# A change to a kernel

A Trainium2 kernel in raw Bass. Each change is traced through the code before it is run; then its result is given, and at the end why.

## The inputs

From the reference program:

~~~python
kernel_name = 'mk_conv_preact_d2_conv_nchw256_140a3e'
~~~

The reference program's inputs, by name, type and shape:

~~~text
x: float32 [1, 256, 96, 96]
L0_conv_Wq: float32 [256, 256]
L0_conv_bq: float32 [256]
L0_conv_Wk: float32 [256, 256]
L0_conv_bk: float32 [256]
L0_conv_Wv: float32 [256, 256]
L0_conv_bv: float32 [256]
L1_conv_weight_matrix: float32 [2304, 256]
~~~

## The kernel

This version passes the check below.

~~~python
from contextlib import ExitStack
import numpy as np
import concourse.bass as bass
from concourse import mybir
ALU = mybir.AluOpType
ACT = mybir.ActivationFunctionType
AX = mybir.AxisListType
F32 = mybir.dt.float32
F32R = mybir.dt.float32r
BF16 = mybir.dt.bfloat16
U16 = mybir.dt.uint16
P = 128
C, H, W = 256, 96, 96
HALVES = C // P
PIX = H * W
TILES = PIX // P
CHUNK = 512
CHUNKS = PIX // CHUNK
CT = CHUNK // P
PAIRS = CHUNKS // 2
VLEAD = CHUNKS - PAIRS
GROUPS = 32
GC = C // GROUPS
MODS = 8
NB = 25
RC = 3 * P
RT = RC // P
RCH = PIX // RC
TRIPLES = MODS
MEMBERS = RCH // TRIPLES
ROUND = 2.0 ** 23
LOADS = 6
LOADW = PIX // LOADS
EPS = 1e-5
SBLK = 32
SK = 3 * SBLK
NK = 3 * HALVES
POS = 6
WT = 4
CR = 16
TR = CR // WT
CCH = H // CR
CW = CR * W
XR = CR + 2
VS = 3
YS = 20
def frequency_tables():
    def f32r(a):
        b = a.astype(np.float32).view(np.uint32).astype(np.uint64)
        b = (b + 0x7FF + ((b >> 12) & 1)) & 0xFFFFF000
        return b.astype(np.uint32).view(np.float32)
    def bf16_bits(a):
        b = a.astype(np.float32).view(np.uint32).astype(np.uint64)
        return ((b + 0x7FFF + ((b >> 16) & 1)) >> 16).astype(np.uint16)
    def bf16_value(bits):
        return (bits.astype(np.uint32) << 16).view(np.float32).astype(np.float64)
    def basis(n):
        a = 2 * np.pi * np.arange(n) / n
        return np.stack([np.ones(n), np.cos(a), np.sin(a), np.cos(2 * a), np.sin(2 * a)])
    bh, bw = basis(H), basis(W)
    fwd = np.einsum("ih,jw->hwij", bh, bw).reshape(PIX, NB)
    table = np.zeros((PIX, 3, SBLK), np.uint16)
    rest = fwd
    for part in range(3):
        bits = bf16_bits(rest)
        table[:, part, :NB] = bits
        rest = rest - bf16_value(bits)
    forward = np.ascontiguousarray(table.reshape(TILES, P, SK).transpose(1, 0, 2))
    def even(b):
        return np.stack([b[0], 2 * b[1], 2 * b[2], b[3], b[4]])
    def odd(b):
        z = np.zeros_like(b[0])
        return np.stack([z, z, z, -b[4], b[3]])
    eh, ew, oh, ow = even(bh), even(bw), odd(bh), odd(bw)
    prod = lambda a, b: np.einsum("ih,jw->ijhw", a, b).reshape(NB, PIX) / PIX
    inverse = np.zeros((SK, RCH, 2, RC), np.float32)
    for part, g in enumerate((prod(eh, ew) - prod(oh, ow), prod(eh, ow) + prod(oh, ew))):
        hi = f32r(g)
        lo = f32r(g - hi)
        for block, v in enumerate((hi, lo, hi)):
            inverse[block * SBLK:block * SBLK + NB, :, part, :] = v.reshape(NB, RCH, RC)
    return forward, np.ascontiguousarray(inverse)
def small_constants():
    out = np.zeros((P, 2 * P + SK), np.float32)
    out[:, :P] = np.eye(P)
    out[:, P:2 * P] = np.kron(np.eye(P // GC), np.full((GC, GC), 1.0 / GC))
    for a in range(3):
        for b in range(3):
            for r in range(NB):
                out[a * SBLK + r, 2 * P + b * SBLK + r] = 1.0
    return out
def past(value):
    return not isinstance(value, int) or value > 0
def peeled(eng, count, body):
    body(0, True)
    with eng.Fori(1, count) as i:
        body(i, False)
def alternating(eng, body):
    body(0, 0, 0)
    body(1, 1, 0)
    with eng.Fori(1, PAIRS) as j:
        body(2 * j, 0, j)
        body(2 * j + 1, 1, j)
def build(nc, x, wqT, bq, wvT, bv, wconv, forward, inverse, consts, out):
    ctx = ExitStack()
    with ctx:
        def sb(name, shape, dt=F32):
            return ctx.enter_context(nc.sbuf_tensor(name, shape, dt))
        def sem(name):
            return ctx.enter_context(nc.semaphore(name))
        value = sb("value", [P, HALVES, PIX])
        rstd = sb("rstd", [P, 2, HALVES])
        nbias = sb("nbias", [P, 2, HALVES])
        zeros = sb("zeros", [P, HALVES, W])
        front = ExitStack()
        def fb(name, shape, dt=F32):
            return front.enter_context(nc.sbuf_tensor(name, shape, dt))
        with nc.sbuf_tensor("xn", [P, HALVES, PIX], F32) as xn:
            pass
        u_w = sb("u_w", [P, NK, POS, 2, C], F32R)
        region_w = fb("region_w", [P, NK * 3 * C])
        fwd_words = TILES * SK // 2
        fwd_u16 = region_w[:, 0:fwd_words].bitcast(U16)
        fwd_sb = region_w[:, 0:fwd_words].bitcast(BF16)
        raw = region_w[:, 0:NK * 3 * C].rearrange("p (n r o) -> p n r o", n=NK, r=3)
        bq_rows = region_w[:, fwd_words:fwd_words + C]
        bq_rest = region_w[:, fwd_words + C:fwd_words + 2 * C]
        sums_sb = region_w[:, fwd_words + 2 * C:fwd_words + 3 * C]
        scratch = fb("scratch", [P, 5632])
        level = scratch[:, 0:2048].rearrange("p (s a n) -> p s a n", s=2, a=HALVES)
        nearest = scratch[:, 2048:3072].bitcast(BF16).rearrange("p (s a n) -> p s a n", s=2, a=HALVES)
        whole = scratch[:, 3072:4096].bitcast(BF16).rearrange("p (s a n) -> p s a n", s=2, a=HALVES)
        qT = scratch[:, 4096:5120].bitcast(BF16).rearrange("p (s t c) -> p s t c", s=2, t=CT)
        wv_sb = scratch[:, 5120:5632].rearrange("p (a o) -> p a o", a=HALVES)
        table_ring = fb("table_ring", [SK, MEMBERS, 2, RC], F32R)
        sq_re = scratch[:, 0:HALVES * RC]
        sq_im = scratch[:, HALVES * RC:2 * HALVES * RC]
        fq = scratch[:, 2 * HALVES * RC:5 * HALVES * RC].rearrange("p (u a n) -> p u a n", u=MEMBERS, a=HALVES)
        x_ring = scratch[:, 5 * HALVES * RC:5 * HALVES * RC + 3 * RC].rearrange("p (u n) -> p u n", u=3)
        mask_rep = scratch[:, 5 * HALVES * RC + 3 * RC:5 * HALVES * RC + 4 * RC].rearrange(
            "p (d g k) -> p d g k", d=RT, k=MODS)
        w_sum = fb("w_sum", [P, 2, C])
        w_exact = fb("w_exact", [P, 4, C])
        class_max = fb("class_max", [P, MEMBERS, MODS, RT])
        column_max = fb("column_max", [P, MEMBERS * MODS, RT])
        wq_sb = fb("wq_sb", [P, HALVES, C])
        cst = fb("cst", [P, 2 * P + SK])
        ident, group_mean, stacker = cst[:, 0:P], cst[:, P:2 * P], cst[0:SK, 2 * P:2 * P + SK]
        ident_b = fb("ident_b", [P, P], BF16)
        ones_b = fb("ones_b", [SK, P], BF16)
        bq_parts = fb("bq_parts", [SK, C], BF16)
        bq_cast = fb("bq_cast", [SK, C], BF16)
        stacked = fb("stacked", [SK, C], F32R)
        bv_sb = fb("bv_sb", [P, HALVES])
        stats = fb("stats", [P, HALVES, RCH, 6])
        mv = fb("mv", [P, HALVES, 2])
        gn_t = fb("gn_t", [P, 8, HALVES])
        ext = fb("ext", [P, 2, LOADS])
        qz = fb("qz", [P, 6, HALVES])
        front.close()
        v_ring = sb("v_ring", [P, VS, 2, TR, HALVES, W + 2], F32R)
        xc = sb("xc", [P, XR, HALVES, W])
        t_buf = sb("t_buf", [P, 2, TR, HALVES * W])
        v_buf = sb("v_buf", [P, 2, TR, HALVES * W])
        odd_b = sb("odd_b", [P, HALVES, TR, W])
        sum_b = sb("sum_b", [P, HALVES, TR, W])
        psum = ctx.enter_context(nc.psum_tensor("psum", [P, 8, CHUNK], F32))
        qT_ps = psum[:, 0:2].rearrange("p s n -> p (s n)").bitcast(BF16).rearrange(
            "p (s t c) -> p s t c", s=2, t=CT)
        v_ps = psum[:, 4:6]
        sums_ps = psum[:, 6]
        small_ps = psum[:, 7]
        field_ps = psum[:, 0:4, 0:RC].rearrange("p (f a) n -> p f a n", f=2)
        query_ps = psum[:, 4:4 + RT, 0:C]
        mask_ps = psum[:, 7, 0:RC]
        s_x = [[sem(f"x_in{a}_{i}") for i in range(LOADS)] for a in range(HALVES)]
        s_cst, s_wv, s_bias, s_fwd, s_wq = (sem(n) for n in (
            "cst_in", "wv_in", "bias_in", "fwd_in", "wq_in"))
        s_table = [sem(f"table_in{u}") for u in range(MEMBERS)]
        s_xr = [sem(f"x_again{u}") for u in range(3)]
        dve_step = sem("dve_step")
        s_prep, s_bq = sem("prep_done"), sem("bq_parts_step")
        s_ident = sem("bf16_identities")
        s_gps = sem("group_psum")
        s_gin = sem("group_in")
        s_var = sem("variance_ready")
        s_std = sem("std_ready")
        s_norm = sem("norm_ready")
        s_xn = sem("xn_ready")
        s_ext = sem("extrema_ready")
        s_qz = sem("level_scale_ready")
        s_abs, s_level, s_near, s_quant = (sem(n) for n in (
            "abs_ready", "level_ready", "nearest_ready", "quantised"))
        s_T, s_qT, s_dft = sem("transposed"), sem("qT_ready"), sem("sums_added")
        s_v, s_vout = sem("v_product"), sem("v_ready")
        s_ssb, s_stack_ps, s_stack = (sem(n) for n in ("sums_copied", "sums_stacked_psum", "sums_stacked"))
        s_field, s_sq, s_pow, s_fq = (sem(n) for n in (
            "field_ready", "squares_ready", "power_ready", "fq_ready"))
        s_query, s_qmax = sem("query_ready"), sem("query_reduced")
        s_col, s_rep, s_mT = sem("column_max_step"), sem("mask_spread"), sem("mask_transposed")
        s_gain, s_x1, s_stat2 = sem("gained"), sem("x1_ready"), sem("x1_counted")
        s_raw = [sem("raw_in_first"), sem("raw_in_last")]
        s_wexact, s_whi, s_wlo = sem("weight_exact"), sem("weight_hi"), sem("weight_lo")
        s_above = sem("above_ready")
        s_zero, s_halo, s_xc = sem("zeros_ready"), sem("halo_ready"), sem("chunk_rows_ready")
        s_t, s_vt, s_hi, s_lo = (sem(n) for n in ("transform_step", "transformed", "hi_ready", "lo_ready"))
        s_m, s_e, s_sd, s_y = (sem(n) for n in ("product_ready", "product_copied", "sum_diff_ready", "rows_added"))
        s_stored = sem("out_stored")
        block = ctx.enter_context(nc.Block())
        def weight(n, p):
            if p < 4:
                return w_exact[:, p]
            return raw[:, bass.ds(n, 1), (0, 2)[p - 4]].rearrange("p o c -> p (o c)")
        def weight_part(n, p, part):
            return u_w[:, bass.ds(n, 1), p, part].rearrange("p o c -> p (o c)")
        def member(i, j):
            return bass.ds((i + TRIPLES * j) * RC, RC)
        def transformed(p):
            return v_buf[:, p % 2].rearrange("p t (k w) -> p (t k) w", w=W)
        def split_part(p, part):
            return v_ring[:, p % VS, part, :, :, 1:W + 1].rearrange("p t k w -> p (t k) w")
        def product(p, m):
            return psum[:, (HALVES * p + m) % 6, 0:TR * W].rearrange("p (t w) -> p t w", w=W)
        @block.sync
        def _(sp):
            for a in range(HALVES):
                for i in range(LOADS):
                    sp.dma_start(xn[:, a, i * LOADW:(i + 1) * LOADW],
                                 x[a * P:(a + 1) * P, i * LOADW:(i + 1) * LOADW]).then_inc(s_x[a][i], 16)
                if a == 0:
                    sp.dma_start(cst[:, :], consts).then_inc(s_cst, 16)
            sp.dma_start(fwd_u16, forward.rearrange("p t k -> p (t k)")).then_inc(s_fwd, 16)
            sp.dma_start(wv_sb, wvT.rearrange("(a p) o -> p a o", p=P)).then_inc(s_wv, 16)
            sp.dma_start(wq_sb[:, :, :], wqT.rearrange("(a p) o -> p a o", p=P)).then_inc(s_wq, 16)
            sp.dma_start(bv_sb[:, :], bv).then_inc(s_bias, 16)
            sp.wait_ge(s_prep, 3)
            for r in range(3):
                sp.dma_start(bq_rows[r * SBLK:r * SBLK + 1, :], bq.rearrange("(a n) -> a n", a=1)
                             ).then_inc(s_bias, 16)
            for n in range(NK):
                used = -(-(n + 1) * 3 * C // (CT * SK // 2))
                if used > CHUNKS:
                    sp.wait_ge(s_bq, 8)
                    sp.wait_ge(s_stack_ps, 1)
                sp.wait_ge(s_dft, min(used, CHUNKS))
                sp.dma_start(raw[:, n], wconv.rearrange("(a p) (s r o) -> a p s r o", p=P, s=3, r=3)[n // 3, :, n % 3]
                             ).then_inc(s_raw[used > CHUNKS], 16)
            def x_again(i, first):
                for n in range(MEMBERS * HALVES):
                    j, a = n // HALVES, n % HALVES
                    if past(6 * i + n - 2):
                        sp.wait_ge(s_x1, 6 * i + n - 2)
                    sp.dma_start(x_ring[:, n % 3], x[a * P:(a + 1) * P, member(i, j)]).then_inc(s_xr[n % 3], 16)
            sp.wait_ge(s_v, 2 * CHUNKS)
            peeled(sp, TRIPLES, x_again)
            with sp.Fori(0, CCH) as i:
                sp.wait_ge(s_y, YS * i + YS)
                sp.dma_start(out.rearrange("(a p) n -> p a n", p=P)[:, :, bass.ds(i * CW, CW)],
                             value[:, :, bass.ds(i * CW, CW)]).then_inc(s_stored, 16)
            sp.wait_ge(s_stored, 16 * CCH)
        @block.gpsimd
        def _(pool):
            pool.memset(bq_rows[0:SK, :], 0.0).then_inc(s_prep, 1)
            pool.memset(ones_b[:, :], 1.0).then_inc(s_prep, 1)
            pool.memset(bq_parts[:, :], 0.0).then_inc(s_prep, 1)
            pool.memset(zeros[:, :, :], 0.0).then_inc(s_zero, 1)
            def table(i, j):
                pool.dma_start(table_ring[:, j], inverse[:, bass.ds(i + TRIPLES * j, 1)].rearrange(
                    "k o f n -> k (o f) n")).then_inc(s_table[j], 16)
            def residual(i, j):
                for a in range(HALVES):
                    n = HALVES * j + a
                    pool.wait_ge(s_xr[n % 3], 16 * (2 * i + n // 3 + 1))
                    pool.wait_ge(s_gain, 6 * i + n + 1)
                    v = value[:, a, member(i, j)]
                    pool.tensor_tensor(v, v, x_ring[:, n % 3], ALU.add).then_inc(s_x1, 1)
            def weights_lo(n, j):
                for k, p in enumerate(((4, 5), (0, 1), (2, 3))[j]):
                    pool.wait_ge(s_whi, 6 * n + 2 * j + k + 1)
                    pool.tensor_tensor(weight_part(n, p, 1), weight(n, p), weight_part(n, p, 0).bitcast(F32),
                                       ALU.subtract).then_inc(s_wlo, 1)
            def triple(i, tables=True, before=True, unit=None):
                for j in range(MEMBERS):
                    if tables:
                        pool.wait_ge(s_field, 3 * i + j + 1)
                        table(i + 1, j)
                    if before:
                        residual(i - 1, j)
                    if unit is not None:
                        weights_lo(unit, j)
            for j in range(MEMBERS):
                table(0, j)
            pool.wait_ge(s_bias, 16 * 4)
            done = 0
            for part in range(3):
                rows = slice(part * SBLK, part * SBLK + 1)
                src = bq_rows if part == 0 else bq_rest
                pool.tensor_copy(bq_cast[:, :], src[0:SK, :]).then_inc(s_bq, 1)
                pool.wait_ge(s_bq, done + 1)
                pool.tensor_copy(bq_parts[rows, :], bq_cast[rows, :]).then_inc(s_bq, 1)
                pool.wait_ge(s_bq, done + 2)
                if part < 2:
                    pool.tensor_tensor(bq_rest[0:SK, :], src[0:SK, :], bq_cast[:, :], ALU.subtract).then_inc(s_bq, 1)
                    pool.wait_ge(s_bq, done + 3)
                done += 3
            triple(0, before=False, unit=0)
            with pool.Fori(1, NK) as i:
                triple(i, unit=i)
            with pool.Fori(NK, TRIPLES - 1) as i:
                triple(i)
            triple(TRIPLES - 1, tables=False)
            triple(TRIPLES, tables=False)
            pool.wait_ge(s_norm, 3)
            for col in (0, W + 1):
                pool.memset(v_ring[:, :, :, :, :, col:col + 1].rearrange("p s l t k c -> p (s l t k) c").bitcast(F32), 0.0
                            ).then_inc(s_zero, 1)
        @block.scalar
        def _(act):
            def std(n, lo, hi):
                act.wait_ge(s_var, n)
                act.activation(gn_t[:, 4, lo:hi], gn_t[:, 3, lo:hi], ACT.Sqrt).then_inc(s_std, 1)
            def normalise(a):
                act.wait_ge(s_norm, a + 1)
                with act.Fori(0, LOADS) as c:
                    v = xn[:, a, bass.ds(c * LOADW, LOADW)]
                    act.activation(v, v, ACT.Identity, bias=nbias[:, 0, a:a + 1],
                                   scale=rstd[:, 0, a:a + 1]).then_inc(s_xn, 1)
            def levels(c, slot, j):
                if not isinstance(c, int):
                    act.wait_ge(s_quant, c - 1)
                act.activation(level[:, slot], xn[:, :, bass.ds(c * CHUNK, CHUNK)], ACT.Abs).then_inc(s_abs, 1)
                act.wait_ge(s_abs, c + 1)
                for a in range(HALVES):
                    act.activation(level[:, slot, a], level[:, slot, a], ACT.Relu, bias=qz[:, 4, a:a + 1],
                                   scale=qz[:, 3, a:a + 1]).then_inc(s_level, 1)
                if not isinstance(c, int):
                    v_copy(j + (VLEAD - 1), slot)
            def v_copy(c, m):
                act.wait_ge(s_v, 2 * c + m + 1)
                act.activation(value[:, m, bass.ds(c * CHUNK, CHUNK)], v_ps[:, m],
                               ACT.Identity, bias=bv_sb[:, m:m + 1]).then_inc(s_vout, 1)
            std(1, 0, 1)
            normalise(0)
            std(2, 1, 2)
            normalise(1)
            act.wait_ge(s_bias, 16 * 4)
            with act.Fori(0, VLEAD) as c:
                v_copy(c, 0)
                v_copy(c, 1)
            act.wait_ge(s_qz, 2)
            alternating(act, levels)
            v_copy(CHUNKS - 1, 0)
            v_copy(CHUNKS - 1, 1)
            def squares(i, j):
                n = 3 * i + j
                act.wait_ge(s_field, n + 1)
                if past(n):
                    act.wait_ge(s_pow, n)
                act.activation(sq_im.rearrange("p (a n) -> p a n", a=HALVES), field_ps[:, 1], ACT.Square
                               ).then_inc(s_sq, 1)
                if past(n):
                    act.wait_ge(s_fq, n)
                act.activation(sq_re.rearrange("p (a n) -> p a n", a=HALVES), field_ps[:, 0], ACT.Square
                               ).then_inc(s_sq, 1)
            def root(i, j):
                n = 3 * i + j
                act.wait_ge(s_pow, n + 1)
                if past(3 * n - 6):
                    act.wait_ge(s_query, 3 * n - 6)
                act.activation(fq[:, j].rearrange("p a n -> p (a n)"), sq_re, ACT.Sqrt).then_inc(s_fq, 1)
            def spread(i, j):
                act.wait_ge(s_col, 5 * i + 5)
                if past(3 * i + j):
                    act.wait_ge(s_mT, 3 * i + j)
                src = column_max.rearrange("p (k j) (d g) -> p j d g k", j=MEMBERS, g=1)[:, j]
                act.activation(mask_rep, src.broadcast_to([P, RT, P // MODS, MODS]), ACT.Copy).then_inc(s_rep, 1)
            def weights_hi(n, j):
                if j > 0:
                    act.wait_ge(s_wexact, 6 * n + 2 * j + 2)
                for p in ((4, 5), (0, 1), (2, 3))[j]:
                    act.activation(weight_part(n, p, 0), weight(n, p), ACT.Copy).then_inc(s_whi, 1)
            def triple(i, query=True, before=True, unit=None):
                for j in range(MEMBERS):
                    if query:
                        squares(i, j)
                    if before and j > 0:
                        spread(i - 1, j - 1)
                    elif before and past(i - 1):
                        spread(i - 2, MEMBERS - 1)
                    if query:
                        root(i, j)
                    if unit is not None:
                        weights_hi(unit, j)
            act.wait_ge(s_raw[0], 4 * 16)
            triple(0, before=False, unit=0)
            triple(1, unit=1)
            act.wait_ge(s_raw[1], 2 * 16)
            with act.Fori(2, NK) as i:
                triple(i, unit=i)
            with act.Fori(NK, TRIPLES) as i:
                triple(i)
            triple(TRIPLES, query=False)
            spread(TRIPLES - 1, MEMBERS - 1)
            std(3, 0, 2)
            act.wait_ge(s_norm, 3)
            act.wait_ge(s_zero, 3)
            def rows(c, lo, n, halves=(0, 1)):
                for k in halves:
                    src = value[:, k, bass.ds(c * CW + (lo - 1) * W, n * W)]
                    act.activation(xc[:, lo:lo + n, k, :], src.rearrange("p (h w) -> p h w", w=W), ACT.Identity,
                                   bias=nbias[:, 1, k:k + 1], scale=rstd[:, 1, k:k + 1]).then_inc(s_xc, 1)
            def next_rows(c, last=False):
                act.wait_ge(s_vt, POS * c)
                act.activation(xc[:, 0:2], xc[:, CR:XR], ACT.Copy).then_inc(s_halo, 1)
                act.wait_ge(s_halo, c + 1)
                if last:
                    act.activation(xc[:, XR - 1], zeros[:, :, :], ACT.Copy).then_inc(s_halo, 1)
                rows(c, 2, CR - 1 if last else CR)
            def hi(c, p, first=False):
                q = POS * c + p
                act.wait_ge(s_vt, q + 1)
                if not (first and p < VS):
                    act.wait_ge(s_m, 2 * q - 2 * VS + 2)
                act.activation(split_part(p, 0), transformed(p), ACT.Copy).then_inc(s_hi, 1)
            def copy_product(i, p, first):
                for m in range(HALVES):
                    act.wait_ge(s_m, 2 * (POS * i + p) + m + 1)
                    if p == 3 or not first:
                        act.wait_ge(s_y, YS * i + (8 if p == 3 else 0))
                    act.activation(odd_b[:, m], product(p, m), ACT.Copy).then_inc(s_e, 1)
            def conv_copies(i, first=False, before_last=False, last=False):
                for p in range(POS):
                    if p in (2, 4):
                        copy_product(i, p - 1, first)
                    if p < POS - 2:
                        hi(i, p + 2, first)
                    elif not last:
                        hi(i + 1, p + 2 - POS)
                    if p == 2 and not last:
                        next_rows(i + 1, before_last)
            act.activation(xc[:, 0], zeros[:, :, :], ACT.Copy).then_inc(s_halo, 1)
            rows(0, 1, XR - 1, (0,))
            hi(0, 0, True)
            hi(0, 1, True)
            conv_copies(0, first=True)
            with act.Fori(1, CCH - 2) as i:
                conv_copies(i)
            conv_copies(CCH - 2, before_last=True)
            conv_copies(CCH - 1, last=True)
        @block.tensor
        def _(pe):
            def group_sums(n, lo, hi):
                pe.wait_ge(s_gin, 2 * n + 1)
                pe.matmul(small_ps[:, 8 * n:8 * n + hi - lo], group_mean, mv[:, lo:hi, 0],
                          start=True, stop=True).then_inc(s_gps, 1)
                pe.wait_ge(s_gin, 2 * n + 2)
                pe.matmul(small_ps[:, 8 * n + 4:8 * n + 4 + hi - lo], group_mean, gn_t[:, 2, lo:hi],
                          start=True, stop=True).then_inc(s_gps, 1)
            def transposes(c, slot, j):
                pe.wait_ge(s_quant, c + 1)
                if not isinstance(c, int):
                    pe.wait_ge(s_qT, c - 1)
                for t in range(CT):
                    for a in range(HALVES):
                        last = pe.transpose(qT_ps[:, slot, t, a * P:(a + 1) * P],
                                            whole[:, slot, a, t * P:(t + 1) * P], ident_b[:, :])
                last.then_inc(s_T, 1)
                v_half(j + VLEAD, slot, False)
                if not (isinstance(c, int) and c == 0):
                    sums(c - 1, 1 - slot, start=isinstance(c, int))
            def sums(c, slot, start=False, stop=False):
                pe.wait_ge(s_qT, c + 1)
                for t in range(CT):
                    last = pe.matmul(sums_ps[0:SK, 0:C], fwd_sb[:, bass.ds((c * CT + t) * SK, SK)],
                                     qT[:, slot, t], start=start and t == 0, stop=stop and t == CT - 1)
                last.then_inc(s_dft, 1)
            def v_half(c, m, first):
                if not first:
                    pe.wait_ge(s_vout, 2 * c + m - 1)
                for k in range(HALVES):
                    last = pe.matmul(v_ps[:, m], wv_sb[:, k, m * P:(m + 1) * P],
                                     xn[:, k, bass.ds(c * CHUNK, CHUNK)], start=k == 0, stop=k == HALVES - 1)
                last.then_inc(s_v, 1)
            pe.wait_ge(s_cst, 16)
            group_sums(0, 0, 1)
            group_sums(1, 1, 2)
            pe.wait_ge(s_ident, 1)
            pe.wait_ge(s_fwd, 16)
            pe.wait_ge(s_wv, 16)
            pe.wait_ge(s_xn, 2 * LOADS)
            v_half(0, 0, True)
            v_half(0, 1, True)
            with pe.Fori(1, VLEAD) as c:
                v_half(c, 0, False)
                v_half(c, 1, False)
            alternating(pe, transposes)
            sums(CHUNKS - 1, 1, stop=True)
            pe.wait_ge(s_ssb, 1)
            pe.matmul(small_ps[0:SK, 0:C], stacker, sums_sb[0:SK, :], start=True, stop=True).then_inc(s_stack_ps, 1)
            def fields(i, j):
                n = 3 * i + j
                pe.wait_ge(s_table[j], 16 * (i + 1))
                for part in (1, 0):
                    if past(2 * n - part):
                        pe.wait_ge(s_sq, 2 * n - part)
                    for a in range(HALVES):
                        last = pe.matmul(field_ps[:, part, a], stacked[:, a * P:(a + 1) * P],
                                         table_ring[:, j, part], start=True, stop=True)
                last.then_inc(s_field, 1)
            def query(i, j):
                n = 3 * i + j
                pe.wait_ge(s_fq, n + 1)
                for d in range(RT):
                    if past(3 * n + d - 2):
                        pe.wait_ge(s_qmax, 3 * n + d - 2)
                    for a in range(HALVES):
                        pe.matmul(query_ps[:, d], fq[:, j, a, d * P:(d + 1) * P], wq_sb[:, a, :],
                                  start=a == 0, stop=False)
                    pe.matmul(query_ps[:, d], ones_b[:, :], bq_parts[:, :], start=False, stop=True
                              ).then_inc(s_query, 1)
            def mask_transposes(i, j):
                pe.wait_ge(s_rep, 3 * i + j + 1)
                if past(6 * i + 2 * j):
                    pe.wait_ge(s_gain, 6 * i + 2 * j)
                for d in range(RT):
                    last = pe.transpose(mask_ps[:, d * P:(d + 1) * P],
                                        mask_rep[:, d].rearrange("p g k -> p (g k)"), ident)
                last.then_inc(s_mT, 1)
            def triple(i, last=False, before=True):
                for j in range(MEMBERS):
                    if j < MEMBERS - 1:
                        fields(i, j + 1)
                    elif not last:
                        fields(i + 1, 0)
                    query(i, j)
                    if before:
                        mask_transposes(i - 1, j)
            pe.wait_ge(s_stack, 1)
            pe.wait_ge(s_wq, 16)
            pe.wait_ge(s_bq, 8)
            pe.wait_ge(s_vout, 2 * CHUNKS)
            fields(0, 0)
            triple(0, before=False)
            triple(1)
            with pe.Fori(2, TRIPLES - 1) as i:
                triple(i)
            triple(TRIPLES - 1, last=True)
            for j in range(MEMBERS):
                mask_transposes(TRIPLES - 1, j)
            group_sums(2, 0, 2)
            def conv(i, first):
                for p in range(POS):
                    pe.wait_ge(s_lo, POS * i + p + 1)
                    for m in range(HALVES):
                        if p in (3, 5):
                            pe.wait_ge(s_sd, 8 * i + (3 if p == 3 else 7) + m)
                        elif p == 4:
                            pe.wait_ge(s_e, 4 * i + m + 1)
                        elif p == 0 and not first:
                            pe.wait_ge(s_e, 4 * i - 1 + m)
                        elif not first:
                            pe.wait_ge(s_y, YS * i - (3 if p == 1 else 1) + m)
                        for n in range(NK):
                            for j, (wl, vl) in enumerate(((0, 0), (0, 1), (1, 0))):
                                last = pe.matmul(product(p, m).rearrange("p t w -> p (t w)"),
                                                 u_w[:, n, p, wl, m * P:(m + 1) * P],
                                                 v_ring[:, p % VS, vl, :, n // 3, n % 3:n % 3 + W],
                                                 start=n == 0 and j == 0, stop=n == NK - 1 and j == 2)
                        last.then_inc(s_m, 1)
            pe.wait_ge(s_wlo, POS * NK)
            peeled(pe, CCH, conv)
        @block.vector
        def _(dve):
            steps = [0]
            def step(ins):
                steps[0] += 1
                ins.then_inc(dve_step, 1)
                dve.wait_ge(dve_step, steps[0])
            def group_norm(layer, n, lo, hi, parts=CHUNKS):
                w = hi - lo
                row = [gn_t[:, j, lo:hi] for j in range(8)]
                for a in range(lo, hi):
                    ins = dve.bn_aggr(mv[:, a, :], stats[:, a, 0:parts].rearrange("p c s -> p (c s)"))
                ins.then_inc(s_gin, 1)
                dve.wait_ge(s_gin, 2 * n + 1)
                dve.wait_ge(s_gps, 2 * n + 1)
                mean = small_ps[:, 8 * n:8 * n + w]
                step(dve.tensor_tensor(row[0], mv[:, lo:hi, 0], mean, ALU.subtract))
                step(dve.tensor_copy(row[1], mean))
                step(dve.tensor_tensor(row[2], row[0], row[0], ALU.mult))
                dve.tensor_tensor(row[2], row[2], mv[:, lo:hi, 1], ALU.add).then_inc(s_gin, 1)
                dve.wait_ge(s_gps, 2 * n + 2)
                dve.tensor_scalar(row[3], small_ps[:, 8 * n + 4:8 * n + 4 + w], EPS, None, ALU.add
                                  ).then_inc(s_var, 1)
                dve.wait_ge(s_std, n + 1)
                dve.wait_ge(s_var, n + 1)
                step(dve.reciprocal(row[5], row[4]))
                step(dve.tensor_tensor(row[6], row[5], row[5], ALU.mult))
                step(dve.tensor_tensor(row[6], row[6], row[3], ALU.mult))
                step(dve.tensor_scalar(row[6], row[6], -0.5, 1.5, ALU.mult, ALU.add))
                step(dve.tensor_tensor(rstd[:, layer, lo:hi], row[5], row[6], ALU.mult))
                dve.scalar_tensor_tensor(nbias[:, layer, lo:hi], row[1], -1.0, rstd[:, layer, lo:hi],
                                         ALU.mult, ALU.mult).then_inc(s_norm, 1)
            def half_stats(a):
                for i in range(LOADS):
                    dve.wait_ge(s_x[a][i], 16)
                    for j in range(LOADW // CHUNK):
                        ins = dve.bn_stats(stats[:, a, i * (LOADW // CHUNK) + j],
                                           xn[:, a, i * LOADW + j * CHUNK:i * LOADW + (j + 1) * CHUNK])
                step(ins)
            def extrema(a):
                with dve.Fori(0, LOADS) as c:
                    dve.wait_ge(s_xn, c + (1 + a * LOADS))
                    for j, op in enumerate((ALU.max, ALU.min)):
                        dve.tensor_reduce(ext[:, j, bass.ds(c, 1)], xn[:, a, bass.ds(c * LOADW, LOADW)], AX.X, op,
                                          apply_absolute_value=True).then_inc(s_ext, 1)
                dve.wait_ge(s_ext, 2 * LOADS * (a + 1))
                z = [qz[:, j, a:a + 1] for j in range(6)]
                step(dve.tensor_reduce(z[0], ext[:, 0, 0:LOADS], AX.X, ALU.max))
                step(dve.tensor_reduce(z[1], ext[:, 1, 0:LOADS], AX.X, ALU.min))
                step(dve.tensor_tensor(z[2], z[0], z[1], ALU.subtract))
                step(dve.reciprocal(z[5], z[2]))
                step(dve.tensor_scalar(z[3], z[5], 255.0 * (1.0 + 2.0 ** -22), None, ALU.mult))
                dve.scalar_tensor_tensor(z[4], z[1], -1.0, z[3], ALU.mult, ALU.mult).then_inc(s_qz, 1)
            def flat(t):
                return t.rearrange("p a n -> p (a n)")
            def quantise(c, slot, j):
                dve.wait_ge(s_level, 2 * c + 2)
                if not isinstance(c, int):
                    dve.wait_ge(s_T, c - 1)
                near, out_ = flat(nearest[:, slot]), flat(whole[:, slot])
                dve.tensor_scalar(near, flat(level[:, slot]), ROUND, -ROUND, ALU.add, ALU.add).then_inc(s_near, 1)
                dve.wait_ge(s_near, c + 1)
                dve.tensor_tensor(out_, flat(level[:, slot]), near, ALU.is_lt).then_inc(s_above, 1)
                if not (isinstance(c, int) and c == 0):
                    copy_tiles(c - 1, 1 - slot)
                dve.wait_ge(s_above, c + 1)
                dve.tensor_tensor(out_, near, out_, ALU.subtract).then_inc(s_quant, 1)
            def copy_tiles(c, slot):
                dve.wait_ge(s_T, c + 1)
                if not isinstance(c, int) or c > 1:
                    dve.wait_ge(s_dft, c - 1)
                dve.tensor_copy(qT[:, slot], qT_ps[:, slot]).then_inc(s_qT, 1)
            half_stats(0)
            group_norm(0, 0, 0, 1)
            half_stats(1)
            group_norm(0, 1, 1, 2)
            dve.tensor_copy(ident_b[:, :], ident).then_inc(s_ident, 1)
            extrema(0)
            extrema(1)
            alternating(dve, quantise)
            copy_tiles(CHUNKS - 1, 1)
            dve.wait_ge(s_dft, CHUNKS)
            dve.tensor_copy(sums_sb[0:SK, :], sums_ps[0:SK, 0:C]).then_inc(s_ssb, 1)
            dve.wait_ge(s_stack_ps, 1)
            step(dve.tensor_copy(stacked[:, :], small_ps[0:SK, 0:C]))
            lo = slice(2 * SBLK, SK)
            dve.tensor_tensor(stacked[lo, :], small_ps[lo, 0:C], stacked[lo, :].bitcast(F32), ALU.subtract
                              ).then_inc(s_stack, 1)
            def power(c):
                dve.wait_ge(s_sq, 2 * c + 2)
                dve.tensor_tensor(sq_re, sq_re, sq_im, ALU.add).then_inc(s_pow, 1)
            def weights(n, part):
                g = [raw[:, bass.ds(n, 1), k].rearrange("p o c -> p (o c)") for k in range(3)]
                a, b = w_sum[:, 0], w_sum[:, 1]
                if part == 0:
                    if past(n):
                        dve.wait_ge(s_wexact, 6 * n)
                    dve.tensor_tensor(a, g[0], g[2], ALU.add).then_inc(s_wexact, 1)
                    dve.scalar_tensor_tensor(b, g[2], 4.0, g[0], ALU.mult, ALU.add).then_inc(s_wexact, 1)
                    return
                if part == 1:
                    dve.wait_ge(s_wexact, 6 * n + 2)
                    if past(n):
                        dve.wait_ge(s_wlo, 6 * n - 2)
                    dve.tensor_tensor(w_exact[:, 0], a, g[1], ALU.add).then_inc(s_wexact, 1)
                    dve.tensor_tensor(w_exact[:, 1], a, g[1], ALU.subtract).then_inc(s_wexact, 1)
                else:
                    if past(n):
                        dve.wait_ge(s_wlo, 6 * n)
                    for p, factor in ((2, 2.0), (3, -2.0)):
                        dve.scalar_tensor_tensor(w_exact[:, p], g[1], factor, b, ALU.mult, ALU.add
                                                 ).then_inc(s_wexact, 1)
            def query_max(i, j):
                n = 3 * i + j
                if past(5 * i):
                    dve.wait_ge(s_col, 5 * i)
                for d in range(RT):
                    dve.wait_ge(s_query, 3 * n + d + 1)
                    dve.tensor_reduce(class_max[:, j, :, d], query_ps[:, d].rearrange("p (c k) -> p k c", k=MODS),
                                      AX.X, ALU.max).then_inc(s_qmax, 1)
            def column_maxima(i):
                first, second, third = (class_max[:, j] for j in range(MEMBERS))
                dve.wait_ge(s_qmax, 9 * i + 9)
                if past(3 * i):
                    dve.wait_ge(s_rep, 3 * i)
                for lo, hi, n in ((1, MODS, 1), (0, 1, 1), (2, MODS, 2), (0, 2, 2)):
                    src = (first, second, third)[n]
                    back = (lo - n) % MODS
                    if (lo, n) == (2, 2):
                        dve.wait_ge(s_col, 5 * i + 2)
                    dve.tensor_tensor(column_max[:, lo:hi], first[:, lo:hi] if n == 1 else column_max[:, lo:hi],
                                      src[:, back:back + hi - lo], ALU.max).then_inc(s_col, 1)
                dve.wait_ge(s_col, 5 * i + 4)
                copies = column_max[:, MODS:].rearrange("p (b s) d -> p b (s d)", b=MEMBERS - 1)
                dve.tensor_copy(copies, column_max[:, 0:MODS].rearrange("p (b s) d -> p b (s d)", b=1).broadcast_to(
                    [P, MEMBERS - 1, MODS * RT])).then_inc(s_col, 1)
            def gains(i, j):
                dve.wait_ge(s_mT, 3 * i + j + 1)
                for a in range(HALVES):
                    v = value[:, a, member(i, j)]
                    dve.scalar_tensor_tensor(v, mask_ps, 1.0, v, ALU.add, ALU.mult).then_inc(s_gain, 1)
            def x1_stats(i, j):
                for a in range(HALVES):
                    dve.wait_ge(s_x1, 6 * i + 2 * j + a + 1)
                    dve.bn_stats(stats[:, a, bass.ds(i + TRIPLES * j, 1)].rearrange("p o s -> p (o s)"),
                                 value[:, a, member(i, j)]).then_inc(s_stat2, 1)
            def triple(i, query=True, last=False, before=True, unit=None, next_unit=None):
                for j in range(MEMBERS):
                    if query and not (last and j == MEMBERS - 1):
                        power(3 * i + j + 1)
                    if query:
                        query_max(i, j)
                        if j == MEMBERS - 1:
                            column_maxima(i)
                    if before:
                        gains(i - 1, j)
                    if j == 0 and unit is not None:
                        weights(unit, 2)
                    elif j == MEMBERS - 1 and next_unit is not None:
                        weights(next_unit, 0)
                        weights(next_unit, 1)
                    if before and j > 0:
                        x1_stats(i - 1, j - 1)
                    elif before and past(i - 1):
                        x1_stats(i - 2, MEMBERS - 1)
            power(0)
            dve.wait_ge(s_raw[0], 4 * 16)
            weights(0, 0)
            weights(0, 1)
            triple(0, before=False, unit=0, next_unit=1)
            triple(1, unit=1, next_unit=2)
            dve.wait_ge(s_raw[1], 2 * 16)
            with dve.Fori(2, NK - 1) as i:
                triple(i, unit=i, next_unit=i + 1)
            triple(NK - 1, unit=NK - 1)
            with dve.Fori(NK, TRIPLES - 1) as i:
                triple(i)
            triple(TRIPLES - 1, last=True)
            triple(TRIPLES, query=False)
            x1_stats(TRIPLES - 1, MEMBERS - 1)
            dve.wait_ge(s_stat2, 2 * RCH)
            group_norm(1, 2, 0, 2, RCH)
            def transform(c, p):
                d = [xc[:, j:j + WT * (TR - 1) + 1:WT].rearrange("p t k w -> p t (k w)") for j in range(6)]
                v, t1, t2 = v_buf[:, p % 2], t_buf[:, 0], t_buf[:, 1]
                steps = (2, 2, 4, 4, 5, 6)[p]
                first = isinstance(c, int) and c == 0
                if p == 0:
                    dve.wait_ge(s_xc, 2 * c + 1)
                if p in (0, 2, 4, 5) and not (first and p == 0):
                    dve.wait_ge(s_vt, POS * c + p)
                if p == 0:
                    dve.scalar_tensor_tensor(t1, d[2], -4.0, d[4], ALU.mult, ALU.add).then_inc(s_t, 1)
                    dve.scalar_tensor_tensor(t2, d[1], -4.0, d[3], ALU.mult, ALU.add).then_inc(s_t, 1)
                elif p == 2:
                    dve.tensor_tensor(t1, d[4], d[2], ALU.subtract).then_inc(s_t, 1)
                    dve.tensor_tensor(t2, d[3], d[1], ALU.subtract).then_inc(s_t, 1)
                elif p == 4:
                    dve.scalar_tensor_tensor(t1, d[2], -5.0, d[4], ALU.mult, ALU.add).then_inc(s_t, 1)
                elif p == 5:
                    dve.scalar_tensor_tensor(t2, d[3], -5.0, d[5], ALU.mult, ALU.add).then_inc(s_t, 1)
                dve.wait_ge(s_t, POS * c + steps)
                if not (first and p < 2):
                    dve.wait_ge(s_lo, POS * c + p - 1)
                if p == 0:
                    ins = dve.tensor_tensor(v, t1, t2, ALU.add)
                elif p == 1:
                    ins = dve.tensor_tensor(v, t1, t2, ALU.subtract)
                elif p in (2, 3):
                    ins = dve.scalar_tensor_tensor(v, t2, 2.0 if p == 2 else -2.0, t1, ALU.mult, ALU.add)
                else:
                    ins = dve.scalar_tensor_tensor(v, d[p - 4], 4.0, t1 if p == 4 else t2, ALU.mult, ALU.add)
                ins.then_inc(s_vt, 1)
            def split(c, p):
                dve.wait_ge(s_hi, POS * c + p + 1)
                dve.tensor_tensor(split_part(p, 1), transformed(p), split_part(p, 0).bitcast(F32), ALU.subtract
                                  ).then_inc(s_lo, 1)
            def out_rows(i, m, j, n=1):
                v = value[:, m, bass.ds(i * CW, CW)].rearrange("p (t j w) -> p j t w", j=WT, w=W)
                return v[:, j:j + 2 * n - 1:2]
            def add(i, m, j, term, factor):
                dst = out_rows(i, m, j).rearrange("p j t w -> p (j t) w")
                dve.scalar_tensor_tensor(dst, term, factor, dst, ALU.mult, ALU.add).then_inc(s_y, 1)
            def take(i, p, first=False):
                if p in (1, 3):
                    base = 8 * i + (0 if p == 1 else 4)
                    for m in range(HALVES):
                        dve.wait_ge(s_e, 4 * i + (p - 1) + m + 1)
                        if not (first and p == 1):
                            dve.wait_ge(s_y, YS * i + (0 if p == 1 else 8))
                        dve.tensor_tensor(sum_b[:, m], product(p - 1, m), odd_b[:, m], ALU.add
                                          ).then_inc(s_sd, 1)
                    for m in range(HALVES):
                        dve.wait_ge(s_sd, base + m + 1)
                        dve.tensor_tensor(odd_b[:, m], product(p - 1, m), odd_b[:, m], ALU.subtract
                                          ).then_inc(s_sd, 1)
                if p == 1:
                    for m in range(HALVES):
                        dve.wait_ge(s_sd, base + m + 3)
                        for j, term in ((0, sum_b), (1, odd_b)):
                            for jj in (j, j + 2):
                                add(i, m, jj, term[:, m], -1.0 / 6.0)
                elif p == 3:
                    for m in range(HALVES):
                        dve.wait_ge(s_sd, base + m + 3)
                        add(i, m, 0, sum_b[:, m], 1.0 / 24.0)
                        add(i, m, 2, sum_b[:, m], 4.0 / 24.0)
                        add(i, m, 1, odd_b[:, m], 2.0 / 24.0)
                        add(i, m, 3, odd_b[:, m], 8.0 / 24.0)
                elif p in (4, 5):
                    for m in range(HALVES):
                        dve.wait_ge(s_m, 2 * (POS * i + p) + m + 1)
                        dve.wait_ge(s_y, YS * i + 16)
                        add(i, m, 0 if p == 4 else 3, product(p, m), 0.25 if p == 4 else 1.0)
            def conv_steps(i, first=False, last=False):
                for p in range(POS):
                    if p < 3:
                        transform(i, p + 3)
                    elif not last:
                        transform(i + 1, p - 3)
                    if p == 0:
                        if not first:
                            take(i - 1, POS - 1)
                    else:
                        take(i, p - 1, first)
                    if p < POS - 2:
                        split(i, p + 2)
                    elif not last:
                        split(i + 1, p + 2 - POS)
            src = value[:, 1, 0:(XR - 1) * W]
            dve.wait_ge(s_norm, 3)
            step(dve.tensor_scalar(xc[:, 1:XR, 1, :], src.rearrange("p (h w) -> p h w", w=W), rstd[:, 1, 1:2],
                                   nbias[:, 1, 1:2], ALU.mult, ALU.add))
            transform(0, 0)
            transform(0, 1)
            split(0, 0)
            transform(0, 2)
            split(0, 1)
            conv_steps(0, first=True)
            with dve.Fori(1, CCH - 1) as i:
                conv_steps(i)
            conv_steps(CCH - 1, last=True)
            take(CCH - 1, POS - 1)
def kernel(x, L0_conv_Wq, L0_conv_bq, L0_conv_Wk, L0_conv_bk, L0_conv_Wv, L0_conv_bv, L1_conv_weight_matrix):
    import concourse.bacc as bacc
    from concourse.bass_utils import run_bass_kernel_spmd
    forward, inverse = frequency_tables()
    order = np.array([MODS * (n // MODS) + 3 * n % MODS for n in range(C)])
    arrays = {
        "x": np.ascontiguousarray(np.asarray(x).reshape(C, PIX)),
        "wqT": np.ascontiguousarray(np.asarray(L0_conv_Wq).T[:, order]),
        "bq": np.ascontiguousarray(np.asarray(L0_conv_bq)[order]),
        "wvT": np.ascontiguousarray(np.asarray(L0_conv_Wv).T),
        "bv": np.ascontiguousarray(np.asarray(L0_conv_bv).reshape(HALVES, P).T),
        "wconv": np.ascontiguousarray(
            np.asarray(L1_conv_weight_matrix).reshape(C, 3, 3, C).transpose(0, 2, 1, 3).reshape(C, 9 * C)),
        "forward": forward,
        "inverse": inverse,
        "consts": small_constants(),
    }
    nc = bacc.Bacc("TRN2", target_bir_lowering=False, num_devices=1)
    aps = {n: nc.dram_tensor(n, a.shape, mybir.dt.from_np(a.dtype), kind="ExternalInput").ap()
           for n, a in arrays.items()}
    out = nc.dram_tensor("out", (C, PIX), F32, kind="ExternalOutput").ap()
    build(nc, **aps, out=out)
    got = run_bass_kernel_spmd(nc, [arrays], core_ids=[0])
    return got.results[0]["out"].reshape(1, C, H, W)
~~~

## The check

Each version is built for the chip and then run in the instruction-level simulator with its race detector on. The run must end, and the outputs must be finite and agree with the reference within bounds. A version can fail by a data race, a semaphore race, a deadlock, NaN or inf, wrong values, a read of memory that it has not written, or a refusal by the build. The simulator fills memory that was never written with NaN and refuses most reads of bytes that still belong to an earlier tile.

## Change 1, to the kernel above

~~~diff
--- before.py
+++ after.py
@@ -18,6 +18,7 @@
 CHUNKS = PIX // CHUNK
 CT = CHUNK // P
 PAIRS = CHUNKS // 2
+VPAIRS = PAIRS - 2
 VLEAD = CHUNKS - PAIRS
 GROUPS = 32
 GC = C // GROUPS
@@ -95,10 +96,11 @@
     body(0, True)
     with eng.Fori(1, count) as i:
         body(i, False)
-def alternating(eng, body):
-    body(0, 0, 0)
-    body(1, 1, 0)
-    with eng.Fori(1, PAIRS) as j:
+def alternating(eng, body, lo, hi):
+    if lo == 0:
+        body(0, 0, 0)
+        body(1, 1, 0)
+    with eng.Fori(max(lo, 1), hi) as j:
         body(2 * j, 0, j)
         body(2 * j + 1, 1, j)
 def build(nc, x, wqT, bq, wvT, bv, wconv, forward, inverse, consts, out):
@@ -325,7 +327,7 @@
                     v = xn[:, a, bass.ds(c * LOADW, LOADW)]
                     act.activation(v, v, ACT.Identity, bias=nbias[:, 0, a:a + 1],
                                    scale=rstd[:, 0, a:a + 1]).then_inc(s_xn, 1)
-            def levels(c, slot, j):
+            def levels(c, slot, j, copy=True):
                 if not isinstance(c, int):
                     act.wait_ge(s_quant, c - 1)
                 act.activation(level[:, slot], xn[:, :, bass.ds(c * CHUNK, CHUNK)], ACT.Abs).then_inc(s_abs, 1)
@@ -333,7 +335,7 @@
                 for a in range(HALVES):
                     act.activation(level[:, slot, a], level[:, slot, a], ACT.Relu, bias=qz[:, 4, a:a + 1],
                                    scale=qz[:, 3, a:a + 1]).then_inc(s_level, 1)
-                if not isinstance(c, int):
+                if copy and not isinstance(c, int):
                     v_copy(j + (VLEAD - 1), slot)
             def v_copy(c, m):
                 act.wait_ge(s_v, 2 * c + m + 1)
@@ -348,9 +350,11 @@
                 v_copy(c, 0)
                 v_copy(c, 1)
             act.wait_ge(s_qz, 2)
-            alternating(act, levels)
+            alternating(act, levels, 0, VPAIRS + 1)
+            alternating(act, lambda c, slot, j: levels(c, slot, j, copy=False), VPAIRS + 1, PAIRS)
+            v_copy(CHUNKS - 2, 0)
+            v_copy(CHUNKS - 2, 1)
             v_copy(CHUNKS - 1, 0)
-            v_copy(CHUNKS - 1, 1)
             def squares(i, j):
                 n = 3 * i + j
                 act.wait_ge(s_field, n + 1)
@@ -387,6 +391,8 @@
                         spread(i - 1, j - 1)
                     elif before and past(i - 1):
                         spread(i - 2, MEMBERS - 1)
+                    if isinstance(i, int) and i == 0 and j == 0:
+                        v_copy(CHUNKS - 1, 1)
                     if query:
                         root(i, j)
                     if unit is not None:
@@ -456,7 +462,7 @@
                 pe.wait_ge(s_gin, 2 * n + 2)
                 pe.matmul(small_ps[:, 8 * n + 4:8 * n + 4 + hi - lo], group_mean, gn_t[:, 2, lo:hi],
                           start=True, stop=True).then_inc(s_gps, 1)
-            def transposes(c, slot, j):
+            def transposes(c, slot, j, v=True):
                 pe.wait_ge(s_quant, c + 1)
                 if not isinstance(c, int):
                     pe.wait_ge(s_qT, c - 1)
@@ -465,7 +471,8 @@
                         last = pe.transpose(qT_ps[:, slot, t, a * P:(a + 1) * P],
                                             whole[:, slot, a, t * P:(t + 1) * P], ident_b[:, :])
                 last.then_inc(s_T, 1)
-                v_half(j + VLEAD, slot, False)
+                if v:
+                    v_half(j + VLEAD, slot, False)
                 if not (isinstance(c, int) and c == 0):
                     sums(c - 1, 1 - slot, start=isinstance(c, int))
             def sums(c, slot, start=False, stop=False):
@@ -493,8 +500,11 @@
             with pe.Fori(1, VLEAD) as c:
                 v_half(c, 0, False)
                 v_half(c, 1, False)
-            alternating(pe, transposes)
+            alternating(pe, transposes, 0, VPAIRS)
+            alternating(pe, lambda c, slot, j: transposes(c, slot, j, v=False), VPAIRS, PAIRS)
+            v_half(CHUNKS - 2, 0, False)
             sums(CHUNKS - 1, 1, stop=True)
+            v_half(CHUNKS - 2, 1, False)
             pe.wait_ge(s_ssb, 1)
             pe.matmul(small_ps[0:SK, 0:C], stacker, sums_sb[0:SK, :], start=True, stop=True).then_inc(s_stack_ps, 1)
             def fields(i, j):
@@ -532,14 +542,17 @@
                         fields(i, j + 1)
                     elif not last:
                         fields(i + 1, 0)
+                    if isinstance(i, int) and i == 0 and j == 0:
+                        pe.wait_ge(s_vout, 2 * CHUNKS)
                     query(i, j)
                     if before:
                         mask_transposes(i - 1, j)
+            v_half(CHUNKS - 1, 0, False)
             pe.wait_ge(s_stack, 1)
+            fields(0, 0)
+            v_half(CHUNKS - 1, 1, False)
             pe.wait_ge(s_wq, 16)
             pe.wait_ge(s_bq, 8)
-            pe.wait_ge(s_vout, 2 * CHUNKS)
-            fields(0, 0)
             triple(0, before=False)
             triple(1)
             with pe.Fori(2, TRIPLES - 1) as i:
@@ -648,7 +661,7 @@
             dve.tensor_copy(ident_b[:, :], ident).then_inc(s_ident, 1)
             extrema(0)
             extrema(1)
-            alternating(dve, quantise)
+            alternating(dve, quantise, 0, PAIRS)
             copy_tiles(CHUNKS - 1, 1)
             dve.wait_ge(s_dft, CHUNKS)
             dve.tensor_copy(sums_sb[0:SK, :], sums_ps[0:SK, 0:C]).then_inc(s_ssb, 1)
~~~

### Trace

1. The hunks in order:
   - Constant `VPAIRS = PAIRS - 2`, which is 7 (CHUNKS 18, PAIRS 9, VLEAD 9).
   - `alternating` gains `lo, hi`, and only `lo == 0` emits the two peeled integer bodies.
   - ACT `levels` gains `copy`.
   - The ACT calls become ranges 0 to 8 with copies and 8 to 9 without, then copies (16,0), (16,1), (17,0).
   - ACT `triple(0)`, j=0, gets `v_copy(17,1)` between `squares` and `root`.
   - PE `transposes` gains `v`, with ranges 0 to 7 with v and 7 to 9 without.
   - PE gets `v_half(16,0)` before `sums(17)` and `v_half(16,1)` after it.
   - PE `triple(0)` gets the `s_vout` 36 wait before `query(0,0)`.
   - PE tail: `v_half(17,0)`, the `s_stack` wait, `fields(0,0)`, `v_half(17,1)`, then the waits on `s_wq` and `s_bq`.
   - DVE call: `alternating(dve, quantise, 0, PAIRS)`.
   - Touched: PSUM banks 4 and 5 (`v_ps`), 0 to 3 (`field_ps`), 4 to 6 (`query_ps`), and `s_v`, `s_vout`.

2. Is every half of every chunk produced and copied once, in matching order? On PE, the lead gives 0 to 8. `v_half(j + VLEAD, slot, False)` for j=0..6 gives 9 to 15, then (16,0), (16,1), (17,0), (17,1). On ACT, the lead gives 0 to 8. `v_copy(j + (VLEAD - 1), slot)` for j=1..7 gives 9 to 15, and j=8 copies nothing. Then come (16,0), (16,1), (17,0) and later (17,1). Both sequences have 36 entries in the same order, so `s_v` and `s_vout` count as their formulas assume. Each semaphore has one incrementing engine.

3. Do the waits in `alternating` survive the split? The second ACT call runs `Fori(8, 9)`, so c is 16 then 17, loop values rather than integers. `act.wait_ge(s_quant, c - 1)` therefore asks for 15 and 16, protecting `level` slots 0 and 1. The kernel's `Fori(NK, TRIPLES - 1)` is also a one-trip loop, from 6 to 7. On PE, j=7,8 gives c=14..17, with `s_qT` waits of 13..16. `start=isinstance(c, int)` is false there, so only `sums(0)`, called at c=1, starts the group in bank 6. DVE emits the same ranges as before.

4. Could a v product overwrite a bank before its copy? `v_half` waits for `s_vout` at `2 * c + m - 1`.
   - (9,0) asks for 17, meaning copies up to (8,0).
   - (16,0) asks for 31: copy (15,0), bank 4.
   - (16,1) asks for 32: copy (15,1), bank 5.
   - (17,0) asks for 33: copy (16,0).
   - (17,1) asks for 34: copy (16,1).

   Each is exactly the last reader of its bank. `v_half(16,0)` falls inside the open `sums` group, but that group is in bank 6; the Trainium skill's PSUM page states that a starting matmul clears bits only in its own 2 KiB bank.

5. `fields(0,0)` now precedes the `s_vout` 36 wait. Does it collide with outstanding copies? `field_ps` is `psum[:, 0:4, 0:RC]`, while the copies read banks 4 and 5. Banks 0 and 1 were last read by DVE in `copy_tiles(16)` and `copy_tiles(17)`, and `pe.wait_ge(s_stack, 1)` stands before the fields, after that DVE work. While ACT squares banks 0 to 3, PE writes bank 5 through `v_half(17,1)`; the banks differ. `fields(0,1)` still waits for `s_sq` 1 and 2 before rewriting.

6. `query_ps` takes banks 4 to 6, and this is where the old wait mattered. The new `pe.wait_ge(s_vout, 2 * CHUNKS)` stands directly before `query(0,0)`, so all 36 copies are finished first. Bank 6 was read by DVE before `s_ssb`, bank 7 before `s_stack`; both waits come earlier on PE. `wq_sb` and `bq_parts` are read only by queries, and their waits still precede `triple(0)`.

7. Does a cycle arise around `v_copy(17,1)`?
   - ACT squares(0,0) waits for `s_field` 1, given by `fields(0,0)`, issued before `v_half(17,1)`.
   - `v_half(17,1)` needs `s_vout` 34, already supplied by ACT before `triple(0)`.
   - ACT `v_copy(17,1)` then sees `s_v` 36.
   - `fields(0,1)` needs only `s_sq` 2 from ACT, made before that copy.
   - PE's 36 wait is met by the copy, and `query(0,0)` needs `s_fq` 1 from the following `root`, which needs `s_pow` 1 from DVE `power(0)`.

   No edge returns.

8. Earlier in the tail, `v_copy(16,0)` needs 33, issued before `sums(17)`. `v_half(17,0)` follows the stack matmul, whose `s_ssb` comes from DVE after `s_dft` 18. DVE there needs only PE sums and its own tile copies, not the delayed ACT copies. ACT's `s_raw[0]` wait of 64 depends on SP loads that need at most `s_dft` 16. SP loads n=4,5 need `s_bq`, `s_stack_ps` and `s_dft` 18; SP then waits for `s_v` 36. All are reachable without the x reload.

9. The late products read `xn` and `wv_sb`; who reuses those bytes? `xn` occupies 2·9216·4 = 73,728 bytes and is released at build. `u_w` has 6·6·2·256·4 = 73,728 bytes in the same place. Its first writer is ACT `weights_hi(0,0)`, issued after `root(0,0)` and so after `v_copy(17,1)`, which waited for `s_v` 36. Completed `v_half(17,1)` therefore precedes it. Pool's `weights_lo` waits for `s_whi`, after that write.

10. `wv_sb` is scratch words 5120 to 5632. Squares use 0 to 1536, `fq` 1536 to 3840, `x_ring` 3840 to 4992, `mask_rep` 4992 to 5376. Only `mask_rep` overlaps it; its first write is `spread(0,0)`, in a later triple, after the same `s_v` 36 wait. `x_ring` overlaps `whole` and `qT`: SP waits for `s_v` 36, and PE raises it after `sums(17)` and after observing `s_stack`. The Trainium skill says matmuls complete in program order.

11. The early squares write `level`'s old words. `s_field` 1 follows PE's `s_stack` wait, hence all DVE quantisation. `fq` over `nearest` and `whole` waits for `s_pow` from DVE.

12. Could `value` chunk 17 be read before its late copy? `gains` waits for `s_mT`, produced by PE after its `s_vout` 36 wait. Residual and statistics follow gains. `bv_sb` is still live, since the buffers overlaying the front are written only in the convolution stage.

13. The riskiest access is `v_half(17,1)` reading `xn` beneath `u_w`, closed by the `s_v` wait of `v_copy(17,1)` ahead of `weights_hi(0, 0)`. The bank 4 and 5 reuse is closed by the moved `s_vout` wait. No new operand form appears and the same arithmetic is performed, so the forecast is a pass.

Verdict before the run: it passes the check (chance of passing: 93 in 100).

### Result

The version failed with a data race.

~~~text
RaceCondition: Single-core race (core 0)
WRITE(scratch) without proper synchronization with prior op READ(scratch) which is DVE instruction #154, but this WRITE is only synchronized with DVE instructions through #152.
Prior Instruction I-2645 : DVE TensorTensor wait:S[nearest_ready]>=R[DVE_tmp_2642] out=[dt.bfloat16@scratch_set+6144:[[11264, 128], [1, 1024]]] in=[dt.float32@scratch_set:[[5632, 128], [1, 1024]], dt.bfloat16@scratch_set+4096:[[11264, 128], [1, 1024]]] op=AluOpType.is_lt  update:S[above_ready]++1
Current Instruction I-668 : ACT Activation out=[dt.float32@scratch_set:[[5632, 128], [1, 1024]]] in=[dt.float32@xn_set+8192:[[18432, 128], [9216, 2], [1, 512]], 0, 1, 0] func=ActivationFunctionType.Abs  update:S[abs_ready]++1
~~~

## Trying a fix

The `Abs` reads `xn` from element 8192 = 16·512, so it is `levels(16)`, rewriting `level` slot 0. Counting DVE instructions, quantise(0) ends at #100 and each later chunk takes four: #152 is the subtract of chunk 13, #154 the `is_lt` of chunk 14. Waiting for `s_quant` 15 would cover #154; `levels(15)` waited only for 14. So `levels(16)` had no wait: the new one-trip range `VPAIRS + 1, PAIRS` (8 to 9) likely gives `j` as an integer, and `if not isinstance(c, int)` then skips it, for chunk 17 too. A repair can make the guard depend on the count, as `past` does. Guarding `c - 1` there keeps both ranges; the other changed loops have at least two trips.

~~~diff
--- before.py
+++ after.py
@@ -329,5 +329,5 @@
                                    scale=rstd[:, 0, a:a + 1]).then_inc(s_xn, 1)
             def levels(c, slot, j, copy=True):
-                if not isinstance(c, int):
+                if past(c - 1):
                     act.wait_ge(s_quant, c - 1)
                 act.activation(level[:, slot], xn[:, :, bass.ds(c * CHUNK, CHUNK)], ACT.Abs).then_inc(s_abs, 1)
~~~

Chunks 0 and 1 still skip the wait, while 16 and 17 now ask for 15 and 16, which follow the last reads of their slots. Those counts come from chunks 14 and 15, whose transposes and products need no later ACT work, so no cycle arises. Loop values still take the wait. The remaining risk is a fault later in the tail that this race hid; the bank and scratch reuse there appears covered. Chance of passing: 92 in 100.

The patched version passed the check.

The pass confirms that the wait missing for chunks 16 and 17 was the fault; the patched version was not run on a chip. The patch cures it, restoring the wait that the earlier kernel emitted, and keeps every part of the change. The same type test remains in `transposes`, `quantise` and the copy guard of `levels`; the loops over `transposes` and `quantise` have at least two trips, and the one-trip range of `levels` passes `copy=False`, so a one-trip split that reaches these tests stays untested. A repair need not go by the count: by the code, an argument that asks for the wait in the second range would emit it as well (not run).

## Why change 1 failed

The deciding rule is that a one-trip `Fori` hands its body a plain integer; it is read from the constant address in the message, and the passing run bears it out, since the patch changes what is emitted only for an integer index above 1. Before the change, `Fori(1, PAIRS)` had eight trips, so chunks 16 and 17 got the `s_quant` wait. The Trainium skill says that engines run unsynchronised and that such access is a real hazard; a chip could overwrite `level` before it is quantised (not run).

The trace in hindsight. Step 3 went wrong: "so c is 16 then 17, loop values rather than integers". It assumed that a one-trip `Fori(8, 9)` yields a loop value, and took `Fori(NK, TRIPLES - 1)` as support. That loop proves nothing: its body on Pool has no wait that depends on the type of the index, and its body on DVE chooses its guarded waits through `past`, which gives the right answer for the integer 6 as well. `levels` instead treats every integer as a peeled first trip, so its wait hangs on the type alone.

The printed code shows that dependence, and that the change creates a one-trip range. How `Fori` treats one trip is not printed. The trace could still have tested the body with an integer 16 and found the wait gone; the patched version emits it for either kind of index.

Step 3's PE claim stands, since `Fori(7, 9)` has two trips. The forecast of a pass in step 13 rested on the false claim and falls with it.

To carry over. When a change splits a loop so that one part has a single trip, check every `isinstance(c, int)` guard in the body as if the index were a plain integer. A wait skipped for the peeled first trips by a guard that tests the type alone is then skipped late in the sequence too.
